# A change to a kernel

A Trainium2 kernel in Tile for eight cores. Each change is traced through the code before it is run; then its result is given, and at the end why.

## The inputs

From the reference program:

~~~python
kernel_name = 'mk_seq_postln_d2_jaxref_r8_f1b0a7'
~~~

The reference program's inputs, by name, type and shape, before any split over the cores:

~~~text
L0_attn_x: bfloat16 [8, 512, 128]
L0_attn_ln_w: bfloat16 [128]
L0_attn_ln_b: bfloat16 [128]
L0_attn_Wq: bfloat16 [128, 64]
L0_attn_Wk: bfloat16 [128, 64]
L0_attn_Wv: bfloat16 [128, 128]
L0_attn_gk_w1: bfloat16 [128, 16]
L0_attn_gk_w2: bfloat16 [16, 64]
L0_attn_gk_b2: bfloat16 [64]
L0_attn_Wg: bfloat16 [128, 128]
L0_attn_rms_w: bfloat16 [8]
L0_attn_Wo: bfloat16 [128, 128]
L0_attn_W1: bfloat16 [128, 256]
L0_attn_b1: bfloat16 [256]
L0_attn_W2: bfloat16 [256, 128]
L0_attn_b2: bfloat16 [128]
L0_ffn_router_w: bfloat16 [8, 128]
L0_ffn_experts_bias: bfloat16 [8]
L0_ffn_w1: bfloat16 [8, 128, 256]
L0_ffn_w3: bfloat16 [8, 128, 256]
L0_ffn_w2: bfloat16 [8, 256, 128]
L0_ffn_sw1: bfloat16 [1, 128, 256]
L0_ffn_sw3: bfloat16 [1, 128, 256]
L0_ffn_sw2: bfloat16 [1, 256, 128]
L1_attn_w_qkv: bfloat16 [384, 128]
L1_attn_w_fc: bfloat16 [128, 128]
L1_attn_b_fc: bfloat16 [128]
L1_attn_gamma: bfloat16 [128]
L1_attn_beta: bfloat16 [128]
L1_ffn_w1: bfloat16 [128, 512]
L1_ffn_b1: bfloat16 [512]
L1_ffn_w2: bfloat16 [512, 128]
L1_ffn_b2: bfloat16 [128]
~~~

## The kernel

This version passes the check below. Lines that stand in the diff are not repeated here, as marked.

~~~python
import numpy as np
from contextlib import ExitStack
from concourse import mybir
F32 = mybir.dt.float32
F16 = mybir.dt.float16
BF = mybir.dt.bfloat16
U32 = mybir.dt.uint32
I32 = mybir.dt.int32
A = mybir.AluOpType
AF = mybir.ActivationFunctionType
AX = mybir.AxisListType.X
EPS = 1e-5
# ... lines 13 to 26 stand in the diff
    out = outs[0]
    c16 = np.zeros((128, 520), np.float16)
    c16[:, :128] = np.eye(128)
    c16[:, 128:256] = 1.0
    c16[:, 256:264] = np.arange(8)
    c16[:, 264:392] = 0.5 * np.eye(128)
    c16[:, 392:520] = (np.eye(128) * 0x3F80).astype(np.uint16).view(np.float16)
    sel = np.zeros((2, 64, 4, 16, 8), np.float16)
    for h in range(16):
        for k in range(4):
            sel[:, h * 4 + k, k, h, :] = 1.0
    c16_d = nc.inline_tensor(c16, name="c16_const")
    sel_d = nc.inline_tensor(sel.reshape(128, 512), name="sel_const")
    with ExitStack() as es:
        es.enter_context(tc.block(schedule_with_timeline_sim=True))
        cp = es.enter_context(tc.sbuf_pool(name="const", bufs=1))
        wp = es.enter_context(tc.sbuf_pool(name="work", bufs=2))
        bk = [es.enter_context(tc.psum_pool(name=f"bank{i}", bufs=1)) for i in range(8)]
        G, U, M = (bk[0], bk[3]), (bk[1], bk[4]), (bk[2], bk[5])
        X = (bk[6], bk[7])
        def ct(shape, dt, name):
            return cp.tile(shape, dt, name=name)
        def ps(pool, name, shape=(128, 2, 256), dt=F32):
            return pool.tile(list(shape), dt, name=name, tag="t")
        def mm(o, l, r, start=False, stop=False):
            return PE.matmul(o, l, r, start=start, stop=stop, skip_group_check=True)
        x = ct([128, 2, 2, 128], BF, "x")
        xin = ins["L0_attn_x"][0].rearrange("(a p i) d -> p a i d", a=2, i=2)
        rows = ct([2, 128], BF, "rows")
        rows2 = ct([1, 128], BF, "rows2")
        b1r = ct([1, 256], BF, "b1r")
        fb1r = ct([1, 512], BF, "fb1r")
        sy, ac, po = nc.sync.dma_start, nc.scalar.dma_start, nc.gpsimd.dma_start
        c16t = ct([128, 520], F16, "c16t")
        def load(name, shape, src, eng=sy):
            t = ct(shape, BF, name)
            eng(out=t[:], in_=src)
            return t
        sy(out=x[:, 0], in_=xin[:, 0])
        ac(out=c16t[:], in_=c16_d[:])
        mhalf = ct([128, 2], F32, "mhalf")
        P.memset(mhalf[:], -0.5)
        sall = ct([128, 28, 9], F32, "sall")
        P.memset(sall[:, :, 6:8], 0.0)
        P.memset(sall[:, :, 8:9], 128 * EPS)
        stt = [sall[:, n, :] for n in range(28)]
        sqs = [ct([128, 32, 9], F32, f"sq{a}") for a in range(2)]
        for t in sqs:
            P.memset(t[:, :, 8:9], 8 * EPS * (0.5 / VS) ** -2)
        gw1 = load("gw1", [128, 16], ins["L0_attn_gk_w1"][:, :], po)
        gw2 = load("gw2", [16, 64], ins["L0_attn_gk_w2"][:, :], po)
        sy(out=x[:, 1], in_=xin[:, 1])
        sy(out=rows[0:1, :], in_=ins["L0_attn_ln_w"][None, :])
        ac(out=rows[1:2, :], in_=ins["L0_attn_ln_b"][None, :])
        gb2 = ct([1, 2, 64], BF, "gb2")
        sy(out=gb2[:], in_=ins["L0_attn_gk_b2"][None, None, :].to_broadcast([1, 2, 64]))
        wk = load("wk", [128, 64], ins["L0_attn_Wk"][:, :])
        wv = load("wv", [128, 128], ins["L0_attn_Wv"][:, :])
        selt = ct([128, 512], F16, "selt")
        sy(out=selt[:], in_=sel_d[:])
        wq = load("wq", [128, 64], ins["L0_attn_Wq"][:, :])
        wg = load("wg", [128, 128], ins["L0_attn_Wg"][:, :])
        wo = load("wo", [128, 128], ins["L0_attn_Wo"][:, :])
        sy(out=rows2[0:1, :].rearrange("p (a b) -> p a b", a=16),
           in_=ins["L0_attn_rms_w"][None, None, :].to_broadcast([1, 16, 8]))
        sy(out=b1r[:], in_=ins["L0_attn_b1"][None, :])
        w1 = load("w1", [128, 256], ins["L0_attn_W1"][:, :])
        w2 = load("w2", [128, 2, 128], ins["L0_attn_W2"].rearrange("(j p) d -> p j d", p=128))
        b2 = load("b2", [1, 128], ins["L0_attn_b2"][None, :])
        rw = load("rw", [8, 128], ins["L0_ffn_router_w"][:, :])
        eb = load("eb", [1, 8], ins["L0_ffn_experts_bias"][None, :])
        mw1 = ct([128, 9, 256], BF, "mw1")
        mw3 = ct([128, 9, 256], BF, "mw3")
        mw2 = ct([128, 9, 2, 128], BF, "mw2")
        sy(out=mw1[:, 8, :], in_=ins["L0_ffn_sw1"][0])
        sy(out=mw3[:, 8, :], in_=ins["L0_ffn_sw3"][0])
        sy(out=mw2[:, 8], in_=ins["L0_ffn_sw2"][0].rearrange("(j p) d -> p j d", p=128))
        for a in range(0, 8, 2):
            sy(out=mw1[:, a:a + 2, :], in_=ins["L0_ffn_w1"][a:a + 2].rearrange("e d h -> d e h"))
            sy(out=mw3[:, a:a + 2, :], in_=ins["L0_ffn_w3"][a:a + 2].rearrange("e d h -> d e h"))
            for e in (a, a + 1):
                sy(out=mw2[:, e], in_=ins["L0_ffn_w2"][e].rearrange("(j p) d -> p j d", p=128))
        wv1 = load("wv1", [128, 128], ins["L1_attn_w_qkv"][256:384, :])
        wfc = load("wfc", [128, 128], ins["L1_attn_w_fc"][:, :])
        bfc = load("bfc", [1, 128], ins["L1_attn_b_fc"][None, :])
        gam = load("gam", [128, 128], ins["L1_attn_gamma"][None, :].to_broadcast([128, 128]))
        bet = load("bet", [128, 128], ins["L1_attn_beta"][None, :].to_broadcast([128, 128]))
        fw1 = load("fw1", [128, 512], ins["L1_ffn_w1"][:, :])
        fw2 = load("fw2", [128, 4, 128], ins["L1_ffn_w2"].rearrange("(j p) d -> p j d", p=128))
        sy(out=fb1r[:], in_=ins["L1_ffn_b1"][None, :])
        fb2 = load("fb2", [1, 128], ins["L1_ffn_b2"][None, :])
        warm = ct([128, 2], F32, "warm")
        S.activation(warm[:], mhalf[:], AF.Softplus)
        ident, ones, iota8 = c16t[:, 0:128], c16t[:, 128:256], c16t[:, 256:264]
        half, identb = c16t[:, 264:392], c16t[:, 392:520].bitcast(BF)
        def act_table(f, dep):
            return S.activation(warm[:], dep, f)
        def order_after(later, earlier):
            tc.add_manual_dep(later.ins, earlier.ins.name,
                              mybir.DependencyInfo(mybir.DependencyClass.NoSync, mybir.DependencyReason.DATA),
                              reason="activation table order")
        def ln_stats(srcs, nm):
            mv = wp.tile([128, 2, 2], F32, name=nm + "mv", tag="mv", bufs=6)
            rs = wp.tile([128, 2], F32, name=nm + "rs", tag="rs", bufs=6)
            sts = [stt.pop() for _ in range(2)]
            for i in range(2):
                V.bn_stats(sts[i][:, 0:6], srcs[i])
            for i in range(2):
                V.bn_aggr(mv[:, i, :], sts[i])
            P.tensor_tensor(rs[:], mv[:, :, 1], mhalf[:], A.pow)
            return mv, rs
        def ln_apply(dst, srcs, mr):
            mv, rs = mr
            return [V.tensor_scalar(dst[i], srcs[i], mv[:, i, 0:1], rs[:, i:i + 1], A.subtract, A.mult)
                    for i in range(2)]
# ... lines 142 to 158 stand in the diff
        wos = ct([128, 128], F16, "wos")
        w1s = ct([128, 256], F16, "w1s")
        lbh = ct([128, 1], F16, "lbh")
# ... lines 162 to 168 stand in the diff
        S.copy(vec[:], vp[:])
        S.copy(lbh[:], vp[:, 1:2])
        for a in range(2):
            h = wp.tile([128, 2, 128], F16, name="h", tag="h")
            ln_apply([h[:, i, :] for i in range(2)], [x[:, a, i, :] for i in range(2)], mr[a])
            hs[a] = h
        for a in range(2):
            hT[a] = wp.tile([128, 256], F16, name="hT", tag="hT")
            tp = tp2(M[a], hs[a], "hTp")
            dst = hT[a][:].rearrange("d (p i) -> d i p", i=2)
            src = tp[:].rearrange("d (i p) -> d i p", i=2)
            if a == 0:
                S.activation(dst, src, AF.Identity, bias=lb, scale=lw)
            else:
                V.tensor_scalar(dst, src, lw, lb, A.mult, A.add)
            if a == 0:
                g1p = ps(G[1], "g1p", (16, 128), BF)
                PE.transpose(g1p[:], gw1[:], identb[:])
                g1t = ct([16, 128], BF, "g1t")
                S.copy(g1t[:], g1p[:])
                w12p = ps(U[1], "w12p", (128, 128))
                mm(w12p[:], g1t[:], gw2[:, None, :].to_broadcast([16, 2, 64]), True, True)
                w12 = ct([128, 128], F16, "w12")
                S.copy(w12[:], w12p[:])
        wke = ct([128, 4, 16, 8], BF, "wke")
        wqe = ct([128, 4, 16, 8], BF, "wqe")
        for w, we in ((wk, wke), (wq, wqe)):
            P.tensor_copy(we[:], w[:].rearrange("p (h k) -> p k h", k=4)[:, :, :, None].to_broadcast([128, 4, 16, 8]))
# ... lines 197 to 384 stand in the diff
            cp8 = ps(M[a], "cp8", (8, 256))
            for i in range(2):
                mm(cp8[:, i * 128:(i + 1) * 128], cw16[:, i, :], half, True, True)
            cwT = wp.tile([8, 256], F16, name="cwT", tag="cwT")
# ... lines 389 to 429 stand in the diff
            for j in range(2):
                for i in range(2):
# ... lines 432 to 572 stand in the diff
~~~

## The check

Each version is built for the chip and then run in the instruction-level simulator with its race detector on. The run must end, and the outputs must be finite and agree with the reference within bounds. A version can fail by a data race, a semaphore race, a deadlock, NaN or inf, wrong values, a read of memory that it has not written, or a refusal by the build. The simulator fills memory that was never written with NaN and refuses most reads of bytes that still belong to an earlier tile. Tile gives a tile its slot at its first write; tiles of one tag take their slots in the order in which the code first writes them, while other ready work may be reordered; a deadlock over slots is found when the kernel is built. The race detector takes semaphore waits and drains, with what follows from them, as order. Queue order serves between TensorE's matmuls and transposes, except in the row-tile case below; on another engine it does not order a compute instruction's write after an earlier compute instruction's read, whatever the distance. It also counts as data races, when nothing orders them, two engines on one PSUM bank and 32-partition quadrant, reads included; two matmuls from different row tiles of one tiling mode into one bank and quadrant; and two Pool instructions in which different Q7 cores both read or both write the same 16 partitions, the cores being counted from each operand's start partition. A wait on an engine's compute instruction covers its earlier compute instructions. Most reads of SBUF or PSUM bytes last written under another tensor's name are refused, padding included.

## Change 1, to the kernel above

~~~diff
--- before.py
+++ after.py
@@ -13,14 +13,6 @@
 VS = 1.0 / 16.0
 def input_shard_spec():
     return {"L0_attn_x": (("core_a", "core_b", "hbm"), None, None)}
-def interleave(gens):
-    live = list(gens)
-    while live:
-        for g in list(live):
-            try:
-                next(g)
-            except StopIteration:
-                live.remove(g)
 def kernel(tc, ins, outs):
     nc = tc.nc
     V, S, P, PE = nc.vector, nc.scalar, nc.gpsimd, nc.tensor
@@ -142,17 +134,13 @@
         def tp2(pool, src, nm):
             tp = ps(pool, nm, (128, 256), F16)
             for i in range(2):
-                late["tp"] = PE.transpose(tp[:, i * 128:(i + 1) * 128], src[:, i, :], ident)
+                PE.transpose(tp[:, i * 128:(i + 1) * 128], src[:, i, :], ident)
             return tp
-        def warm_pe(pool, lhs, n):
-            t = ps(pool, "warmup", (128, 512))
-            for _ in range(n):
-                mm(t[:], lhs, mw1[:, 0:2, :].rearrange("p a b -> p (a b)"), True, True)
         def flat(t):
             return t.rearrange("p i d -> p (i d)")
         late = {}
         gs = ct([128, 2, 256], F16, "gs")
-        state, xn, xT, cws, hT, vts, zps, avfs, hls = ([None, None] for _ in range(9))
+        xn, xT, hT, vts, avfs, hls = ([None, None] for _ in range(6))
         hs = [None, None]
         vec = ct([128, 2], F32, "vec")
         vec2 = ct([128, 1], F32, "vec2")
@@ -162,7 +150,6 @@
         r8 = float(np.sqrt(8.0))
         rwt = ct([128, 8], BF, "rwt")
         lw, lb = vec[:, 0:1], vec[:, 1:2]
-        xsp = {}
         mr = [ln_stats([x[:, a, i, :] for i in range(2)], "l1") for a in range(2)]
         vp = ps(X[0], "vp", (128, 2), BF)
         PE.transpose(vp[:], rows[:], identb[0:2, 0:2])
@@ -197,188 +184,260 @@
         for a in range(2):
             zp = ps(U[a], "zp", (128, 256))
             mm(zp[:], gb2[:].rearrange("p a b -> p (a b)"), ones[0:1, 0:1].to_broadcast([1, 256]), True)
-            zlast = mm(zp[:], w12[:], hT[a][:], False, True)
+            mm(zp[:], w12[:], hT[a][:], False, True)
             avfs[a] = ct([128, 256], F32, f"avf{a}")
-            lastsp = S.activation(avfs[a][:], zp[:], AF.Softplus, scale=-1.0)
-        for a in range(2):
+            S.activation(avfs[a][:], zp[:], AF.Softplus, scale=-1.0)
+        ET = mybir.EngineType
+        es.enter_context(tc.manual_schedule(engines={ET.DVE, ET.PE, ET.Activation, ET.Pool}))
+        def exps(a, eng):
             hls[a] = ct([128, 256], F16, f"hl{a}")
-            ei = S.activation(hls[a][:], avfs[a][:], AF.Exp, scale=-1.0 / 16.0)
-            if a == 0:
-                order_after(ei, lastsp)
+            S.activation(hls[a][:], avfs[a][:], AF.Exp, scale=-1.0 / 16.0)
             alo = ct([128, 256], F32, f"alo{a}")
-            ei = S.activation(alo[64:128, :], avfs[a][64:128, :], AF.Exp, scale=-1.0 / 16.0)
-            if a == 0:
-                order_after(ei, lastsp)
-            (V if a == 0 else P).tensor_tensor(hls[a][64:128, :], alo[64:128, :], hls[a][64:128, :], A.subtract)
-        for a in range(2):
+            S.activation(alo[64:128, :], avfs[a][64:128, :], AF.Exp, scale=-1.0 / 16.0)
+            return lambda: eng.tensor_tensor(hls[a][64:128, :], alo[64:128, :], hls[a][64:128, :], A.subtract)
+        def vproj(a):
             vps = ps(M[a], "vps", (128, 256))
-            vi = mm(vps[:], wv[:], hT[a][:], True, True)
-            if a == 0:
-                order_after(vi, zlast)
+            mm(vps[:], wv[:], hT[a][:], True, True)
             vts[a] = wp.tile([128, 256], F16, name="vt", tag="vt")
             V.tensor_scalar(vts[a][:], vps[:], VS, None, A.mult)
-        acc1 = [None, None]
-        def layer0(a):
-            hTa = hT[a]
-            kvs = []
+        kps, kts, kvs, qps, qts, aps, ops = {}, {}, {}, {}, {}, {}, {}
+        def qk_mm(dst, bank, nm, w, a, j):
+            t = ps(bank, nm)
+            for i in range(2):
+                mm(t[:, i, :], w[:, 2 * j + i].rearrange("p a b -> p (a b)"), hT[a][:], True, True)
+            dst[a, j] = t
+        def kp_mm(a, j):
+            qk_mm(kps, G[a], "kp", wke, a, j)
+        def qp_mm(a, j):
+            qk_mm(qps, M[a], "qp", wqe, a, j)
+        def evac(dst, src, a, j, nm):
+            t = wp.tile([128, 2, 256], F16, name=nm, tag=nm)
+            S.copy(t[:], src[a, j][:])
+            dst[a, j] = t
+        def kv_mul(eng, src, a, j):
+            kv = wp.tile([128, 2, 256], F16, name="kv", tag="kv", bufs=4)
+            eng.tensor_tensor(kv[:], src[a, j][:], vts[a][:, None, :].to_broadcast([128, 2, 256]), A.mult)
+            kvs[a, j] = kv
+        def ap_mm(a, j):
+            ap = ps((U[a], X[1])[j], "ap")
+            for i in range(2):
+                k = 2 * j + i
+                mm(ap[:, i, :], selt[:, k * 128:(k + 1) * 128], hls[a][:], True, True)
+            aps[a, j] = ap
+        sts = [ct([128, 4, 256], F16, f"state{a}") for a in range(2)]
+        pts = [ct([128, 4, 256], F16, f"pt{a}") for a in range(2)]
+        def scan(a, j, i):
+            k = 2 * j + i
+            V.tensor_tensor_scan(sts[a][:, k, :], aps[a, j][:, i, :], kvs[a, j][:, i, :],
+                                 0.0 if a == 0 else sts[0][:, k, 255:256], A.mult, A.add)
+        def pt_mul(eng, a, j):
+            eng.tensor_tensor(pts[a][:, 2 * j:2 * j + 2, :], qts[a, j][:], sts[a][:, 2 * j:2 * j + 2, :], A.mult)
+        def op_mm(a):
+            op = ps(U[a], "op", (128, 256))
+            for i in range(2):
+                for k in range(4):
+                    mm(op[:, i * 128:(i + 1) * 128], pts[a][:, k, i:256:2], ident, k == 0, k == 3)
+            ops[a] = op
+        def small_weights():
+            vp2 = ps(X[0], "vp2", (128, 1), BF)
+            PE.transpose(vp2[:], rows2[:], identb[0:1, 0:1])
+            V.tensor_scalar(vec2[:], vp2[:], r8, None, A.mult)
+            rwp = ps(X[0], "rwp", (128, 8), BF)
+            PE.transpose(rwp[:], rw[:], identb[0:8, 0:8])
+            V.tensor_copy(rwt[:], rwp[:])
+        vproj(0)
+        vproj(1)
+        kp_mm(0, 0)
+        qp_mm(0, 0)
+        kv_mul(V, kps, 0, 0)
+        kp_mm(1, 0)
+        qp_mm(1, 0)
+        small_weights()
+        lo_a = exps(0, V)
+        lo_b = exps(1, P)
+        lo_a()
+        kp_mm(0, 1)
+        kv_mul(V, kps, 0, 1)
+        evac(qts, qps, 0, 0, "qt")
+        ap_mm(0, 0)
+        ap_mm(0, 1)
+        lo_b()
+        evac(kts, kps, 1, 0, "kt")
+        qp_mm(0, 1)
+        scan(0, 0, 0)
+        scan(0, 0, 1)
+        kv_mul(P, kts, 1, 0)
+        kp_mm(1, 1)
+        evac(qts, qps, 0, 1, "qt")
+        gp = ps(G[0], "gp")
+        for b in range(2):
+            for i in range(2):
+                mm(gp[:, b, i * 128:(i + 1) * 128], hT[b][:, i:256:2], wg[:], True, True)
+        ap_mm(1, 0)
+        scan(0, 1, 0)
+        scan(0, 1, 1)
+        evac(kts, kps, 1, 1, "kt")
+        pt_mul(P, 0, 0)
+        kv_mul(P, kts, 1, 1)
+        evac(qts, qps, 1, 0, "qt1")
+        qp_mm(1, 1)
+        scan(1, 0, 0)
+        evac(qts, qps, 1, 1, "qt1")
+        pt_mul(V, 0, 1)
+        ap_mm(1, 1)
+        S.activation(gs[:], gp[:], AF.Silu)
+        scan(1, 0, 1)
+        op_mm(0)
+        acc1 = [ps(X[0], "acc1", (128, 2, 128)), None]
+        mm(flat(acc1[0][:]), ident, flat(x[:, 0]), True)
+        fps1 = [None, None]
+        def ffn_bias(a):
+            fp = ps(G[a], "fp")
             for j in range(2):
-                kp = ps(G[a], "kp")
-                for i in range(2):
-                    ki = mm(kp[:, i, :], wke[:, 2 * j + i].rearrange("p a b -> p (a b)"), hTa[:], True, True)
-                    if a == 0:
-                        order_after(ki, zlast)
-                kv = wp.tile([128, 2, 256], F16, name="kv", tag="kv", bufs=4)
-                vb = vts[a][:, None, :].to_broadcast([128, 2, 256])
-                if a == 0:
-                    V.tensor_tensor(kv[:], kp[:], vb, A.mult)
-                else:
-                    kt = wp.tile([128, 2, 256], F16, name="kt", tag="kt")
-                    late["kt"] = S.copy(kt[:], kp[:])
-                    P.tensor_tensor(kv[:], kt[:], vb, A.mult)
-                kvs.append(kv)
-            yield
-            st = wp.tile([128, 4, 256], F16, name="state", tag="state")
-            pt = wp.tile([128, 4, 256], F16, name="pt", tag="pt")
-            state[a] = st
-            for j in range(2):
-                ap = ps((U[a], X[1])[j], "ap")
-                for i in range(2):
-                    k = 2 * j + i
-                    mm(ap[:, i, :], selt[:, k * 128:(k + 1) * 128], hls[a][:], True, True)
-                qp = ps(M[a], "qp")
-                for i in range(2):
-                    k = 2 * j + i
-                    qi = mm(qp[:, i, :], wqe[:, k].rearrange("p a b -> p (a b)"), hTa[:], True, True)
-                    if a == 1 and j == 1:
-                        order_after(qi, late["op"])
-                qt = wp.tile([128, 2, 256], F16, name="qt", tag="qt")
-                S.copy(qt[:], qp[:])
-                for i in range(2):
-                    k = 2 * j + i
-                    V.tensor_tensor_scan(st[:, k, :], ap[:, i, :], kvs[j][:, i, :],
-                                         0.0 if a == 0 else state[0][:, k, 255:256], A.mult, A.add)
-                eng = P if j == 0 else V
-                eng.tensor_tensor(pt[:, 2 * j:2 * j + 2, :], qt[:], st[:, 2 * j:2 * j + 2, :], A.mult)
-            op = ps(U[a], "op", (128, 256))
-            for i in range(2):
-                for k in range(4):
-                    lastop = mm(op[:, i * 128:(i + 1) * 128], pt[:, k, i:256:2], ident, k == 0, k == 3)
-            late.setdefault("op", lastop)
-            yield
-            if a == 0:
-                gp = ps(G[0], "gp")
-                for b in range(2):
-                    for i in range(2):
-                        mm(gp[:, b, i * 128:(i + 1) * 128], hT[b][:, i:256:2], wg[:], True, True)
-                late["gs"] = S.activation(gs[:], gp[:], AF.Silu)
-                order_after(late["gs"], late["kt"])
-            sq = sqs[a]
-            S.activation(sq[:, :, 0:8], op[:].rearrange("p (h v) -> p h v", v=8), AF.Square)
+                mm(fp[:, j, :], w1[:, j * 128:(j + 1) * 128], lbh[:, 0:1].to_broadcast([128, 256]), j == 0)
+                mm(fp[:, j, :], b1r[:, j * 128:(j + 1) * 128], ones[0:1, 0:1].to_broadcast([1, 256]))
+            fps1[a] = fp
+        ogs, xrs, ys, ons = {}, {}, {}, {}
+        def rms_sq(a):
+            S.activation(sqs[a][:, :, 0:8], ops[a][:].rearrange("p (h v) -> p h v", v=8), AF.Square)
+        def rms_og(a):
             og = wp.tile([128, 256], F32, name="og", tag="og")
-            V.tensor_tensor(og[:], op[:], gs[:, a, :], A.mult)
+            V.tensor_tensor(og[:], ops[a][:], gs[:, a, :], A.mult)
+            ogs[a] = og
+        def rms_sum(a):
             xr = wp.tile([128, 32], F32, name="xr", tag="xr")
-            V.tensor_reduce(xr[:], sq[:], AX, A.add)
+            V.tensor_reduce(xr[:], sqs[a][:], AX, A.add)
             y = wp.tile([128, 32], F32, name="y", tag="y")
-            late["sqrt"] = S.activation(y[:], xr[:], AF.Sqrt)
+            S.activation(y[:], xr[:], AF.Sqrt)
+            ys[a] = y
+        def rms_on(a):
+            y = ys[a]
             V.reciprocal(y[:], y[:])
             on = wp.tile([128, 2, 128], F16, name="on", tag="on")
-            V.tensor_tensor(on[:].rearrange("p a (h v) -> p (a h) v", v=8), og[:].rearrange("p (h v) -> p h v", v=8),
+            V.tensor_tensor(on[:].rearrange("p a (h v) -> p (a h) v", v=8), ogs[a][:].rearrange("p (h v) -> p h v", v=8),
                             y[:, :, None].to_broadcast([128, 32, 8]), A.mult)
-            yield
-            acc1[a] = ps(X[a], "acc1", (128, 2, 128))
-            mm(flat(acc1[a][:]), ident, flat(x[:, a]), True)
-            tp = tp2(M[a], on, "onTp")
-            late.setdefault("onTp", late["tp"])
-            onT = wp.tile([128, 256], F16, name="onT", tag="onT")
-            S.copy(onT[:], tp[:])
+            ons[a] = on
+        def tp_copy(src, a, nm, eng):
+            tp = tp2(M[a], src, nm + "p")
+            t = wp.tile([128, 256], F16, name=nm, tag=nm)
+            (S.copy if eng is S else eng.tensor_copy)(t[:], tp[:])
+            return t
+        def views(t):
+            return [t[:, i, :] for i in range(2)]
+        def attn_out(a):
+            onT = tp_copy(ons[a], a, "onT", S)
             for i in range(2):
                 mm(acc1[a][:, i, :], onT[:, i * 128:(i + 1) * 128], wos[:], False, True)
-            if a == 1:
-                order_after(act_table(AF.Gelu, late["onT0"][:, 0:2]), late["sqrt"])
-            else:
-                late["onT0"] = onT
-            av = [acc1[a][:, i, :] for i in range(2)]
-            m2 = ln_stats(av, "l2")
-            fp = ps(G[a], "fp")
+            return onT
+        def ffn_in(a, m2):
+            h2 = wp.tile([128, 2, 128], F16, name="h2", tag="h2")
+            ln_apply(views(h2), views(acc1[a]), m2)
+            h2T = tp_copy(h2, a, "h2T", S)
             for j in range(2):
-                fi = mm(fp[:, j, :], w1[:, j * 128:(j + 1) * 128], lbh[:, 0:1].to_broadcast([128, 256]), j == 0)
-                order_after(fi, lastop if a == 0 else late["onTp"])
-                mm(fp[:, j, :], b1r[:, j * 128:(j + 1) * 128], ones[0:1, 0:1].to_broadcast([1, 256]))
-            yield
-            h2 = wp.tile([128, 2, 128], F16, name="h2", tag="h2")
-            ln_apply([h2[:, i, :] for i in range(2)], av, m2)
-            tp = tp2(M[a], h2, "h2p")
-            h2T = wp.tile([128, 256], F16, name="h2T", tag="h2T")
-            S.copy(h2T[:], tp[:])
+                mm(fps1[a][:, j, :], w1s[:, j * 128:(j + 1) * 128], h2T[:], False, True)
+            ge = wp.tile([128, 2, 256], F16, name="ge", tag="ge")
+            S.activation(ge[:], fps1[a][:], AF.Gelu)
             mm(flat(acc1[a][:]), ident, flat(x[:, a]))
             mm(flat(acc1[a][:]), ones[0:1, :], b2[:, None, :].to_broadcast([1, 2, 128]))
-            yield
-            ge = wp.tile([128, 2, 256], F16, name="ge", tag="ge")
-            for j in range(2):
-                mm(fp[:, j, :], w1s[:, j * 128:(j + 1) * 128], h2T[:], False, True)
-            S.activation(ge[:], fp[:], AF.Gelu)
+            return ge
+        def ffn_out(a, ge):
             for j in range(2):
                 for i in range(2):
                     mm(acc1[a][:, i, :], ge[:, j, i * 128:(i + 1) * 128], w2[:, j, :], False, j == 1)
-            if a == 1:
-                late["silu"] = act_table(AF.Silu, ge[:, 1, 0:2])
-            m3 = ln_stats(av, "l3")
-            yield
-            n = wp.tile([128, 2, 128], F16, name="xn", tag="xn")
-            xn[a] = n
-            late["xn", a] = ln_apply([n[:, i, :] for i in range(2)], av, m3)
-            tp = tp2(M[a], n, "xTp")
-            xTa = wp.tile([128, 256], F16, name="xT", tag="xT")
-            xT[a] = xTa
-            (V.tensor_copy if a == 0 else S.copy)(xTa[:], tp[:])
-            yield
-        def setup2():
-            vp2 = ps(M[1], "vp2", (128, 1), BF)
-            PE.transpose(vp2[:], rows2[:], identb[0:1, 0:1])
-            V.tensor_scalar(vec2[:], vp2[:], r8, None, A.mult)
-            S.activation(wos[:], wo[:], AF.Copy, scale=vec2[:, 0:1])
-            S.activation(w1s[:], w1[:], AF.Copy, scale=lw)
-            rwp = ps(M[1], "rwp", (128, 8), BF)
-            PE.transpose(rwp[:], rw[:], identb[0:8, 0:8])
-            V.tensor_copy(rwt[:], rwp[:])
-            yield
-        def lag(n, g):
-            for _ in range(n):
-                yield
-            yield from g
-        l0 = [layer0(0), layer0(1)]
-        next(l0[0]); next(l0[0]); next(l0[1]); next(l0[0]); next(l0[1])
-        next(setup2())
-        interleave([l0[0], l0[1]])
+        def xn_apply(a, m3):
+            xn[a] = wp.tile([128, 2, 128], F16, name="xn", tag="xn")
+            ln_apply(views(xn[a]), views(acc1[a]), m3)
+        P.tensor_tensor(wos[:], wo[:], vec2[:, 0:1].to_broadcast([128, 128]), A.mult)
+        P.tensor_tensor(w1s[:], w1[:], lw.to_broadcast([128, 256]), A.mult)
+        rms_sq(0)
+        ffn_bias(0)
+        scan(1, 1, 0)
+        pt_mul(P, 1, 0)
+        rms_og(0)
+        rms_sum(0)
+        scan(1, 1, 1)
+        pt_mul(V, 1, 1)
+        acc1[1] = ps(X[1], "acc1", (128, 2, 128))
+        mm(flat(acc1[1][:]), ident, flat(x[:, 1]), True)
+        op_mm(1)
+        rms_on(0)
+        onT0 = attn_out(0)
+        rms_sq(1)
+        rms_og(1)
+        rms_sum(1)
+        m2a = ln_stats(views(acc1[0]), "l2")
+        ffn_bias(1)
+        act_table(AF.Gelu, onT0[:, 0:2])
+        rms_on(1)
+        onT1 = attn_out(1)
+        mt = ct([128, 128], F16, "mt")
+        mtg = ct([128, 128], F16, "mtg")
+        mbar = ct([128, 1], F32, "mbar")
+        bc = ct([1, 128], F16, "bc")
+        bg = ct([1, 128], F16, "bg")
+        bbar = ct([1, 1], F32, "bbar")
+        gea = ffn_in(0, m2a)
+        V.tensor_reduce(bbar[:], bfc[:], AX, A.add)
+        V.tensor_scalar(bbar[:], bbar[:], 1.0 / 128, None, A.mult)
+        V.tensor_scalar(bc[:], bfc[:], bbar[:, 0:1], None, A.subtract)
+        m2b = ln_stats(views(acc1[1]), "l2")
+        ffn_out(0, gea)
+        geb = ffn_in(1, m2b)
+        m3a = ln_stats(views(acc1[0]), "l3")
+        ffn_out(1, geb)
+        silu_dep = geb[:, 1, 0:2]
+        wfp = ps(U[0], "wfp", (128, 128), BF)
+        PE.transpose(wfp[:], wfc[:], identb[:])
+        wft = ct([128, 128], BF, "wft")
+        S.copy(wft[:], wfp[:])
+        act_table(AF.Silu, silu_dep)
+        mtp = ps(U[0], "mtp", (128, 128))
+        mm(mtp[:], wv1[:], wft[:], True, True)
+        V.tensor_reduce(mbar[:], mtp[:], AX, A.add)
+        V.tensor_scalar(mbar[:], mbar[:], 1.0 / 128, None, A.mult)
+        V.tensor_scalar(mt[:], mtp[:], mbar[:, 0:1], None, A.subtract)
+        xn_apply(0, m3a)
+        xT[0] = tp_copy(xn[0], 0, "xT", V)
+        m3b = ln_stats(views(acc1[1]), "l3")
+        P.tensor_tensor(mtg[:], mt[:], gam[:], A.mult)
+        P.tensor_tensor(bg[:], bc[:], gam[0:1, :], A.mult)
         acc2 = [None, None]
+        cwb = [ct([128, 8, 256], F16, f"cwb{a}") for a in range(2)]
+        sgs, hhs, xss, ups, rt = {}, {}, {}, {}, {}
         def chain(key, inst):
             if key in late:
                 order_after(inst, late[key])
             late[key] = inst
-        def router(a):
+        def logits(a):
             lg = ps(M[a], "lg", (128, 2, 8))
             mm(lg[:].rearrange("p a b -> p (a b)"), ones[0:1, :], eb[:, None, :].to_broadcast([1, 2, 8]), True)
             for i in range(2):
-                late["lg", a] = mm(lg[:, i, :], xT[a][:, i * 128:(i + 1) * 128], rwt[:], False, True)
+                mm(lg[:, i, :], xT[a][:, i * 128:(i + 1) * 128], rwt[:], False, True)
             acc2[a] = ps(X[a], "acc2", (128, 2, 128))
             mm(flat(acc2[a][:]), ident, flat(xn[a][:]), True)
+            rt[a] = lg
+        def route1(a):
+            lg = rt[a]
             top = wp.tile([128, 2, 8], F32, name="top", tag="top")
             idx = wp.tile([128, 2, 8], U32, name="idx", tag="idx")
             for i in range(2):
                 V.max(top[:, i, :], lg[:, i, :])
-            for i in range(2):
-                V.max_index(idx[:, i, :], top[:, i, :], lg[:, i, :])
             df = wp.tile([128, 2, 1], F32, name="df", tag="df")
             V.tensor_tensor(df[:], top[:, :, 1:2], top[:, :, 0:1], A.subtract)
             th = wp.tile([128, 2, 1], F32, name="th", tag="th")
             S.activation(th[:], df[:], AF.Tanh, scale=0.5)
+            for i in range(2):
+                V.max_index(idx[:, i, :], top[:, i, :], lg[:, i, :])
             e12 = wp.tile([128, 2, 2, 8], F32, name="e12", tag="e12")
             for i in range(2):
                 V.tensor_tensor(e12[:, i], iota8[:, None, :].to_broadcast([128, 2, 8]), idx[:, i, 0:2, None].to_broadcast([128, 2, 8]), A.is_equal)
             sm = wp.tile([128, 2, 8], F32, name="sm", tag="sm")
-            si = V.tensor_tensor(sm[:], e12[:, :, 0, :], e12[:, :, 1, :], A.add)
+            V.tensor_tensor(sm[:], e12[:, :, 0, :], e12[:, :, 1, :], A.add)
             dd = wp.tile([128, 2, 8], F32, name="dd", tag="dd")
             V.tensor_tensor(dd[:], e12[:, :, 1, :], e12[:, :, 0, :], A.subtract)
+            rt[a] = (sm, dd, th)
+        def route2(a):
+            sm, dd, th = rt[a]
             V.tensor_tensor(dd[:], dd[:], th[:].to_broadcast([128, 2, 8]), A.mult)
             cw16 = wp.tile([128, 2, 8], F16, name="cw16", tag="cw16")
             V.tensor_tensor(cw16[:], dd[:], sm[:], A.add)
@@ -389,41 +448,40 @@
             V.tensor_copy(cwT[:], cp8[:])
             for e in range(8):
                 chain("cwb", sy(out=cwb[a][:, e, :], in_=cwT[e:e + 1, None, :].to_broadcast([1, 128, 256])))
-        cwb = [ct([128, 8, 256], F16, f"cwb{a}") for a in range(2)]
-        sgs, hhs, xss = {}, {}, {}
-        def gate(a, e, bank):
+        gbanks = [G[0], U[1], G[1]]
+        def gate(a, e):
+            bank = gbanks.pop(0)
+            gbanks.append(bank)
             gp = ps(bank, "mg")
             for j in range(2):
-                gi = mm(gp[:, j, :], mw1[:, e, j * 128:(j + 1) * 128], xT[a][:], True, True)
-                if e == 8:
-                    order_after(gi, late["lg", a])
+                mm(gp[:, j, :], mw1[:, e, j * 128:(j + 1) * 128], xT[a][:], True, True)
             sg = ct([128, 2, 256], F16, f"sg{a}{e}")
-            si = S.activation(sg[:], gp[:], AF.Silu)
-            if a == 0:
-                order_after(si, late["silu"])
+            S.activation(sg[:], gp[:], AF.Silu)
             sgs[a, e] = sg
-            late["sg"] = sg
-        def scale_x(a, e):
+        def scale_x(a, e, eng):
             xs = ct([128, 256], F16, f"xs{a}{e}")
-            chain("xs", P.tensor_tensor(xs[:], xT[a][:], cwb[a][:, e, :], A.mult))
+            eng.tensor_tensor(xs[:], xT[a][:], cwb[a][:, e, :], A.mult)
             xss[a, e] = xs
-        def up_hh(a, e, bank, evac=False):
-            up = ps(bank, "mu")
+        def up(a, e, bank):
+            t = ps(bank, "mu")
             src = xT[a] if e == 8 else xss[a, e]
             for j in range(2):
-                mm(up[:, j, :], mw3[:, e, j * 128:(j + 1) * 128], src[:], True, True)
+                mm(t[:, j, :], mw3[:, e, j * 128:(j + 1) * 128], src[:], True, True)
+            ups[a, e] = t
+        def hid(a, e, mode=0):
+            t, sg = ups[a, e], sgs[a, e]
             hh = wp.tile([128, 2, 256], F16, name="hh", tag="hh", bufs=5)
-            if evac == 2:
+            if mode == 2:
                 ut = wp.tile([128, 256], F16, name="ut2", tag="ut2")
-                S.copy(ut[:], up[:, 1, :])
-                V.tensor_tensor(hh[:, 0, :], up[:, 0, :], sgs[a, e][:, 0, :], A.mult)
-                V.tensor_tensor(hh[:, 1, :], ut[:], sgs[a, e][:, 1, :], A.mult)
-            elif evac:
+                S.copy(ut[:], t[:, 1, :])
+                V.tensor_tensor(hh[:, 0, :], t[:, 0, :], sg[:, 0, :], A.mult)
+                V.tensor_tensor(hh[:, 1, :], ut[:], sg[:, 1, :], A.mult)
+            elif mode == 1:
                 ut = wp.tile([128, 2, 256], F16, name="ut", tag="ut", bufs=3)
-                S.copy(ut[:], up[:])
-                chain("hh", V.tensor_tensor(hh[:], ut[:], sgs[a, e][:], A.mult))
+                S.copy(ut[:], t[:])
+                V.tensor_tensor(hh[:], ut[:], sg[:], A.mult)
             else:
-                chain("hh", V.tensor_tensor(hh[:], up[:], sgs[a, e][:], A.mult))
+                V.tensor_tensor(hh[:], t[:], sg[:], A.mult)
             hhs[a, e] = hh
         def down(a, e):
             hh = hhs[a, e]
@@ -432,141 +490,169 @@
                     mm(acc2[a][:, i, :], hh[:, j, i * 128:(i + 1) * 128], mw2[:, e, j, :], False, e == 7 and j == 1)
         x2 = [wp.tile([128, 2, 128], F16, name="x2", tag="x2") for _ in range(2)]
         x2b = [wp.tile([128, 2, 128], F16, name="x2b", tag="x2b") for _ in range(2)]
-        with tc.high_priority():
-            router(0)
-        gate(0, 8, G[0])
-        up_hh(0, 8, U[0])
+        x2g = [wp.tile([128, 2, 128], F16, name="x2g", tag="x2g") for _ in range(2)]
+        logits(0)
+        gate(0, 8)
+        up(0, 8, U[0])
+        route1(0)
+        gate(0, 0)
+        xn_apply(1, m3b)
+        gate(0, 1)
+        route2(0)
+        xT[1] = tp_copy(xn[1], 1, "xT", V)
+        gate(0, 2)
+        hid(0, 8)
+        logits(1)
+        gate(0, 3)
+        route1(1)
+        gate(1, 8)
+        down(0, 8)
+        up(1, 8, U[0])
+        gate(0, 4)
+        route2(1)
+        gate(0, 5)
+        hid(1, 8)
+        gate(0, 6)
+        down(1, 8)
+        gate(0, 7)
+        gate(1, 0)
+        pool_xs = lambda a, e: scale_x(a, e, V if e % 2 == 1 and (a, e) != (1, 7) else P)
+        ub = (M[0], U[0], M[1])
         for e in range(8):
-            gate(0, e, (U[1], G[0])[e % 2])
-        with tc.high_priority():
-            router(1)
-        for e in range(8):
-            scale_x(0, e)
-        gate(1, 8, G[1])
-        up_hh(1, 8, U[0])
-        down(0, 8)
-        down(1, 8)
-        ub = (M[0], U[0], M[1])
-        gb = (G[1], U[1], G[0])
-        for e in range(8):
-            up_hh(0, e, ub[e % 3])
-            gate(1, e, gb[e % 3])
+            pool_xs(0, e)
+            up(0, e, ub[e % 3])
+            if e < 7:
+                gate(1, e + 1)
+            hid(0, e, 1 if e > 5 else 0)
             if e:
                 down(0, e - 1)
+        m4 = [None, None]
+        act_table(AF.Gelu, sgs[1, 7][:, 0, 0:2])
+        def x2_apply(a):
+            ln_apply(views(x2[a]), views(acc2[a]), m4[a])
+        def x2_pool(dst, a, w, op):
+            P.tensor_tensor(dst[a][:], x2[a][:], w[:, None, :].to_broadcast([128, 2, 128]), op)
+        ub = (U[0], M[1], M[0], G[1], U[1])
         for e in range(8):
-            scale_x(1, e)
-        wfp = ps(G[0], "wfp", (128, 128), BF)
-        PE.transpose(wfp[:], wfc[:], identb[:])
-        wft = ct([128, 128], BF, "wft")
-        S.copy(wft[:], wfp[:])
-        mtp = ps(G[0], "mtp", (128, 128))
-        mm(mtp[:], wv1[:], wft[:], True, True)
-        mt = ct([128, 128], F16, "mt")
-        S.copy(mt[:], mtp[:])
-        ET = mybir.EngineType
-        es.enter_context(tc.manual_schedule(engines={ET.DVE, ET.PE, ET.Activation, ET.Pool}))
-        def x2_apply(a):
-            ln_apply([x2[a][:, i, :] for i in range(2)], [acc2[a][:, i, :] for i in range(2)], m4[a])
-        m4 = [None, None]
-        ub = (U[0], M[1], M[0], G[1], U[1])
-        act_table(AF.Gelu, late["sg"][:, 0, 0:2])
-        for e in range(8):
-            up_hh(1, e, ub[e % 5], 2 if e == 7 else e % 4 != 3)
+            pool_xs(1, e)
+            up(1, e, ub[e % 5])
             if e == 0:
                 down(0, 7)
-            if e == 1:
-                m4[0] = ln_stats([acc2[0][:, i, :] for i in range(2)], "l4")
-            if e == 4:
+            if e == 2:
+                m4[0] = ln_stats(views(acc2[0]), "l4")
+            hid(1, e, 1 + (e == 7))
+            if e == 5:
                 x2_apply(0)
             if e > 2:
                 down(1, e - 3)
+        x2_pool(x2g, 0, gam, A.mult)
+        x2_pool(x2b, 0, bet, A.add)
         for e in range(5, 8):
             down(1, e)
-        m4[1] = ln_stats([acc2[1][:, i, :] for i in range(2)], "l4")
+        m4[1] = ln_stats(views(acc2[1]), "l4")
+        sbp = ps(G[0], "sbp", (128, 128))
+        acc3 = [ps(X[0], "acc3", (128, 2, 128)), None]
+        accg = [ps(M[0], "accg", (128, 2, 128)), None]
+        for i in range(2):
+            mm(sbp[:], x2[0][:, i, :], ones, i == 0)
+        def acc_init(a):
+            if a:
+                acc3[a] = ps(X[a], "acc3", (128, 2, 128))
+                accg[a] = ps(M[a], "accg", (128, 2, 128))
+            mm(flat(acc3[a][:]), ident, flat(x2[a][:]), True)
+            mm(flat(acc3[a][:]), ones[0:1, :], bc[:, None, :].to_broadcast([1, 2, 128]))
+        def accg_init(a):
+            mm(flat(accg[a][:]), ident, flat(x2g[a][:]), True)
+            mm(flat(accg[a][:]), ones[0:1, :], bg[:, None, :].to_broadcast([1, 2, 128]))
+        def attn_add(acc, w):
+            for i in range(2):
+                mm(acc[:, i, :], sb[:], w[:], False, True)
+        acc_init(0)
+        accg_init(0)
         x2_apply(1)
-        for a in range(2):
-            P.tensor_tensor(x2b[a][:], x2[a][:], bet[:, None, :].to_broadcast([128, 2, 128]), A.add)
-        acc3 = [None, None]
-        sbp = ps(M[1], "sbp", (128, 128))
-        for a in range(2):
-            for i in range(2):
-                mm(sbp[:], x2[a][:, i, :], ones, a + i == 0, a + i == 2)
-            acc3[a] = ps(X[a], "acc3", (128, 2, 128))
-            mm(flat(acc3[a][:]), ident, flat(x2[a][:]), True)
-            mm(acc3[a][:], ones[0:1, :], bfc[:, None, :].to_broadcast([1, 2, 128]))
-            if a == 0:
-                warm_pe(M[0], ident, 5)
+        for i in range(2):
+            mm(sbp[:], x2[1][:, i, :], ones, False, i == 1)
         sb = ct([128, 128], F16, "sb")
         S.copy(sb[:], sbp[:])
+        x2_pool(x2g, 1, gam, A.mult)
+        acc_init(1)
         for a in range(2):
-            for i in range(2):
-                mm(acc3[a][:, i, :], sb[:], mt[:], False, True)
-        fpss = []
+            attn_add(acc3[a], mt)
+        attn_add(accg[0], mtg)
+        fpss = [[None, None], [None, None]]
+        def ffn2_bias(a, jj):
+            fp = ps((G, U)[jj][a], "fp2")
+            for i in range(2):
+                j = 2 * jj + i
+                mm(fp[:, i, :], fb1r[:, j * 128:(j + 1) * 128], ones[0:1, 0:1].to_broadcast([1, 256]), i == 0)
+            fpss[a][jj] = fp
+        accg_init(1)
+        attn_add(accg[1], mtg)
         for a in range(2):
-            fps = []
             for jj in range(2):
-                fp = ps((G, U)[jj][a], "fp2")
-                for i in range(2):
-                    j = 2 * jj + i
-                    mm(fp[:, i, :], fb1r[:, j * 128:(j + 1) * 128], ones[0:1, 0:1].to_broadcast([1, 256]), i == 0)
-                fps.append(fp)
-            fpss.append(fps)
-        warm_pe(M[0], ident, 13)
+                ffn2_bias(a, jj)
         mine = [ct([128, 256], BF, f"mine{a}") for a in range(2)]
         every = [ct([128, 8, 256], BF, f"every{a}") for a in range(2)]
         oview = out.rearrange("r (a p i) d -> a p r (i d)", a=2, i=2)
         h6 = [wp.tile([128, 2, 128], F16, name="h6", tag="h6") for _ in range(2)]
         x3s = [wp.tile([128, 2, 128], F16, name="x3", tag="x3") for _ in range(2)]
-        us = [wp.tile([128, 2, 128], F16, name="u5", tag="u5") for _ in range(2)]
-        def tail(a, cc):
-            av = [acc3[a][:, i, :] for i in range(2)]
-            mv, rs = ln_stats(av, "l5")
-            yield
-            for i in range(2):
-                V.scalar_tensor_tensor(us[a][:, i, :], av[i], mv[:, i, 0:1], gam[:], A.subtract, A.mult)
-            yield
-            for i in range(2):
-                V.scalar_tensor_tensor(h6[a][:, i, :], us[a][:, i, :], rs[:, i:i + 1], x2b[a][:, i, :], A.mult, A.add)
-            yield
-            hv = [h6[a][:, i, :] for i in range(2)]
-            m6 = ln_stats(hv, "l6")
-            yield
-            x3 = x3s[a]
-            acc4 = ps(X[a], "acc4", (128, 2, 128))
-            mm(acc4[:], ones[0:1, :], fb2[:, None, :].to_broadcast([1, 2, 128]), True)
-            ln_apply([x3[:, i, :] for i in range(2)], hv, m6)
-            tp = tp2(M[a], x3, "x3p")
-            x3T = wp.tile([128, 256], F16, name="x3T", tag="x3T")
-            if a == 0:
-                S.copy(x3T[:], tp[:])
-            else:
-                V.tensor_copy(x3T[:], tp[:])
-            yield
-            ge = wp.tile([128, 4, 256], F16, name="ge2", tag="ge2")
-            fps = fpss[a]
-            for j in range(4):
-                mm(fps[j // 2][:, j % 2, :], fw1[:, j * 128:(j + 1) * 128], x3T[:], False, True)
-            mm(flat(acc4[:]), ident, flat(x3[:]))
-            yield
-            for jj in range(2):
-                S.activation(ge[:, 2 * jj:2 * jj + 2, :], fps[jj][:], AF.Gelu)
-                for j in (2 * jj, 2 * jj + 1):
-                    for i in range(2):
-                        mm(acc4[:, i, :], ge[:, j, i * 128:(i + 1) * 128], fw2[:, j, :], False, j == 3)
-            yield
-            av = [acc4[:, i, :] for i in range(2)]
-            m7 = ln_stats(av, "l7")
-            yield
+        acc4 = [None, None]
+        x3Ts, ges = [None, None], [None, None]
+        def h6_make(a, rs):
+            for i in range(2):
+                V.scalar_tensor_tensor(h6[a][:, i, :], accg[a][:, i, :], rs[:, i:i + 1], x2b[a][:, i, :], A.mult, A.add)
+        def x3_make(a, m6):
+            acc4[a] = ps(X[a], "acc4", (128, 2, 128))
+            mm(acc4[a][:], ones[0:1, :], fb2[:, None, :].to_broadcast([1, 2, 128]), True)
+            ln_apply(views(x3s[a]), views(h6[a]), m6)
+        def ffn2_in(a, jj):
+            for j in (2 * jj, 2 * jj + 1):
+                mm(fpss[a][jj][:, j % 2, :], fw1[:, j * 128:(j + 1) * 128], x3Ts[a][:], False, True)
+        def gelu2(a, jj):
+            if jj == 0:
+                ges[a] = wp.tile([128, 4, 256], F16, name="ge2", tag="ge2")
+            S.activation(ges[a][:, 2 * jj:2 * jj + 2, :], fpss[a][jj][:], AF.Gelu)
+        def ffn2_out(a, jj):
+            for j in (2 * jj, 2 * jj + 1):
+                for i in range(2):
+                    mm(acc4[a][:, i, :], ges[a][:, j, i * 128:(i + 1) * 128], fw2[:, j, :], False, j == 3)
+        def finish(a, m7, cc):
             mv, rs = m7
+            av = views(acc4[a])
             for i in range(2):
                 V.tensor_scalar(mine[a][:, i * 128:(i + 1) * 128], av[i], mv[:, i, 0:1], rs[:, i:i + 1], A.subtract, A.mult)
                 ev = every[a][:, :, i * 128:(i + 1) * 128]
                 cc.remote_dma_broadcast_einops(ev, mine[a][:, i * 128:(i + 1) * 128], remote_sem=cc.sems[2 * a + i], repeat="R p f -> S p R f")
                 cc.wait_inc(cc.sems[2 * a + i], 16, acquire=[ev])
-            yield
         with tc.collective(replica_groups=[list(range(8))], shared_outs=[every[0][:], every[1][:]], sems=4) as cc:
-            g = [tail(0, cc), tail(1, cc)]
-            for c in "AABAABBABABABABABAB":
-                next(g["AB".index(c)], None)
+            m5a = ln_stats(views(acc3[0]), "l5")
+            m5b = ln_stats(views(acc3[1]), "l5")
+            x2_pool(x2b, 1, bet, A.add)
+            h6_make(0, m5a[1])
+            m6a = ln_stats(views(h6[0]), "l6")
+            h6_make(1, m5b[1])
+            m6b = ln_stats(views(h6[1]), "l6")
+            x3_make(0, m6a)
+            x3Ts[0] = tp_copy(x3s[0], 0, "x3T", S)
+            ffn2_in(0, 0)
+            gelu2(0, 0)
+            ffn2_in(0, 1)
+            gelu2(0, 1)
+            mm(flat(acc4[0][:]), ident, flat(x3s[0][:]))
+            x3_make(1, m6b)
+            x3Ts[1] = tp_copy(x3s[1], 1, "x3T", V)
+            ffn2_in(1, 0)
+            gelu2(1, 0)
+            ffn2_out(0, 0)
+            ffn2_in(1, 1)
+            gelu2(1, 1)
+            ffn2_out(0, 1)
+            mm(flat(acc4[1][:]), ident, flat(x3s[1][:]))
+            m7a = ln_stats(views(acc4[0]), "l7")
+            ffn2_out(1, 0)
+            ffn2_out(1, 1)
+            finish(0, m7a, cc)
+            m7b = ln_stats(views(acc4[1]), "l7")
+            finish(1, m7b, cc)
         for a in range(2):
             nc.sync.dma_start(out=oview[a], in_=every[a][:])
~~~

### Trace

1. The diff by hunk.
   - Hunk 1 removes `interleave`.
   - Hunk 2 drops `warm_pe` and `late["tp"]`, and shrinks the state lists.
   - Hunk 3 drops `xsp`.
   - Hunk 4 moves `manual_schedule` to just after the softplus, so DVE, PE, Activation and Pool run in written order from there. Layer 0 becomes straight-line helpers on banks G, U, M, X. New tiles are `qt1`, `state{a}`/`pt{a}` as constants, `mtg`, `mbar`, `bc`, `bg` and `bbar`. `mt` is now centred.
   - Hunk 5 rotates gates over `gbanks = [G[0], U[1], G[1]]`, and splits `up` from `hid`.
   - Hunk 6 adds `x2g` and `accg` (bank M), drops `us`, and writes out the tail.

2. Every PSUM pool has one slot, so with fixed order a bank's next first write must not precede, on PE, work that the release of the old tile depends on. Does layer 0 form a cycle?
   - G[0]: `kp(0,0)` is released by V's `kv_mul(V, kps, 0, 0)`, written before `kp_mm(0, 1)`. `kp(0,1)` goes to V, then `gp`, which Silu frees before `ffn_bias(0)`.
   - G[1]: `g1p`, then `kp(1,0)`, freed by `evac(kts, kps, 1, 0, "kt")` before `kp_mm(1, 1)`, whose evac precedes `ffn_bias(1)`.
   - M[0]: `vps`, freed by V's `vts`, then `qp(0,0)`, freed by its evac before `qp_mm(0, 1)`, which is evacuated before `onTp`. M[1] matches: `evac(qts, qps, 1, 0, "qt1")` stands before `qp_mm(1, 1)`.
   - U[0]: `zp`, `ap(0,0)` (two scans), `op`, written after those scans. U[1]: `zp`, `ap(1,0)`, `op_mm(1)` after `scan(1, 0, 1)`.
   - X[1]: `ap(0,1)`, whose scans precede `ap_mm(1, 1)`; its scans precede `acc1[1]`. X[0]: `vp`, `vp2`, `rwp`, `acc1[0]`, each copied out first.
   
   Every releasing reader stands above the next writer, so no wait points forward.

3. SBUF tags of layer 0. `kv` has 4 slots and exactly four tiles. `kt`, `qt` and `qt1` have two slots and two tiles each. `sts` and `pts` are separate constants. `scan(1, 0, 0)` takes `sts[0][:, 0, 255:256]`, written by `scan(0, 0, 1-…)`'s sibling with k=0. To be precise: k = 2j+i, so that writer is `scan(0, 0, 0)`; for k=3 it is `scan(0, 1, 1)`, above `scan(1, 1, 1)`. Read after write in every case.

4. Could `exps`, split into Act work and a deferred lambda, leave `hls` half-made? `lo_a()` runs before `ap_mm(0, 0)`, `lo_b()` before `ap_mm(1, 0)`. Both operands start at partition 64, the same as the output. The Pool version is the only Pool access to `hls[1]` and `alo[1]`.

5. Operand legality. The Trainium skill's PSUM page bars GpSimd from PSUM. New Pool work reads `kts`, `vts`, `qts`, `sts`, `wo`, `vec2`, `w1`, `vec`, `mt`, `gam`, `bc`, `x2` and `bet`, all SBUF. V takes at most one PSUM tensor: `kps` with `vts`, `ap` with `kv`, `accg` with `x2b`, `mtp` alone. Reductions `bbar` and `mbar` are F32. `vec2` is written in `small_weights()` before `wos`; `rwt` before `logits`.

6. Statistics slots: `stt` holds 28, popped two per `ln_stats`. Calls are l1 to l7, twice each: 14 × 2 = 28, so none runs out. `mv` and `rs` have 6 slots; l4's first is the seventh and reuses l1's, long read.

7. FFN of layer 0. `fps1` starts with `j == 0`, clearing the bank; the second half's columns have clear bits and overwrite. `acc1` starts once over the whole tile. The residual matmuls in `ffn_in` come after `ln_apply(views(h2), views(acc1[a]), m2)`, a write after a read that Tile orders. No later `start` hits an open group in the same bank.

8. U[0] next takes `wfp`, copied to `wft`, then `mtp`. `mtp` is read by the reduce and by `mt`, both on V before `up(0, 8, U[0])`'s wait matters: V reaches `mt` ahead of `route1(0)`. That closes.

9. Gates by bank: (0,8) G0, (0,0) U1, (0,1) G1, (0,2) G0, (0,3) U1, (1,8) G1, (0,4) G0, (0,5) U1, (0,6) G1, (0,7) G0, (1,0) U1; in the loop (1,1) G1 … (1,7) G1. Each Silu is written directly after its gate, so reuse three gates later always finds a preceding release. `logits(1)` needs `xT[1]`, made just above; `gate(1, 8)` follows.

10. `hh` has 5 slots, with indices (0,8)=0, (1,8)=1, (0,e)=2+e, (1,e)=10+e. `hid(0,5)` (7) needs `down(0,0)`, issued at e=1. `hid(1,0)` (10) needs (0,3), issued at e=4. `hid(1,5)` (15) needs `down(1,0)`, issued at e=3; `hid(1,7)` needs (1,2), issued at e=5. `ut` has 3 slots and V consumes it at once. No cycle.

11. `up` banks: first loop M0, U0, M1 in turn, ending with e=7 on U0; `hid(0, 7, 1)` copies it out before `up(1, 0, U[0])`. In the second loop G1 at e=3 follows gate (1,7)'s Silu, and U1 at e=4 follows gate (1,6). `scale_x` reads `cwb`, filled by the `sy` DMAs; SP is outside the manual order and for their data those DMAs need only `cwT`.

12. Is the new algebra equal? Old: `(acc3 - mean)*gam*rs + x2b`. New: `accg*rs + x2b`, with `accg = x2*gam + bg + sb·mtg`. The mean term vanishes only if x2, `mt` rows and `bc` have zero mean over the features. x2 is a normalized row; `mt` subtracts `mbar` along the free (output) axis; `bc` subtracts `bbar`. `gam` multiplies the same axis. What remains is F16 rounding, small.

13. Tail banks. `accg[0]` on M0 follows `hid(1,7)` (7%5=2 is M0), written earlier; `accg[1]` on M1 follows e=6. `sbp` on G0 follows gate (1,5), and its copy precedes `ffn2_bias(0, 0)`. `x3Tp` on M[a] follows `h6_make(a)`, and `acc4` on X[a] follows the l5 statistics. `x2g[1]` and `x2b[1]` are written before `accg_init(1)` and `h6_make(1)`.

14. Could `finish(0, …)` with `wait_inc` ahead of `m7b` hang? The old string "AABAABBABABABABABAB" gives A its ninth step before B's eighth, so that order is the old one. Each core sends before waiting.

15. Space: the additions are `qt1` 2 KiB, `x2g` 1 KiB and small constants, with `u5` removed. Growth is small.

16. Weighing: no forward wait, unwritten read or illegal operand was found. The riskiest new access is `accg` in M with its skipped mean; `V.tensor_scalar(mt[:], mtp[:], mbar[:, 0:1], None, A.subtract)` and the earlier `hid(1, e, 1 + (e == 7))` close it. The forecast is that the version should pass.

Verdict before the run: it passes the check (chance of passing: 82 in 100).

### Result

The version passed the check.

## Why change 1 passed

A near version deadlocked:

~~~text
concourse.bass_interp.DeadlockException: Deadlock detected!
Tile mu_556 (needed by I-557, InstMatmult from kernel.py::44) is waiting for a slot of tag 't' of pool 'bank1' (bufs=1); all of that tag's slots are held by mtp_514.
If the tiles on a line above must be live at the same time, raise bufs= for their tag or give some of them another tag.
Core 0, ins I-558, InstMatmult from kernel.py::44 deadlocked waiting for instruction I-557, InstMatmult from kernel.py::44 to start in instruction I-558
Core 0, ins I-577, InstMatmult from kernel.py::44 deadlocked waiting for instruction I-558, InstMatmult from kernel.py::44 to start in instruction I-577
[cut]
~~~

From that version to this one:

~~~diff
--- before.py
+++ after.py
@@ -371,5 +371,14 @@
         rms_on(1)
         onT1 = attn_out(1)
+        mt = ct([128, 128], F16, "mt")
+        mtg = ct([128, 128], F16, "mtg")
+        mbar = ct([128, 1], F32, "mbar")
+        bc = ct([1, 128], F16, "bc")
+        bg = ct([1, 128], F16, "bg")
+        bbar = ct([1, 1], F32, "bbar")
         gea = ffn_in(0, m2a)
+        V.tensor_reduce(bbar[:], bfc[:], AX, A.add)
+        V.tensor_scalar(bbar[:], bbar[:], 1.0 / 128, None, A.mult)
+        V.tensor_scalar(bc[:], bfc[:], bbar[:, 0:1], None, A.subtract)
         m2b = ln_stats(views(acc1[1]), "l2")
         ffn_out(0, gea)
@@ -385,22 +394,12 @@
         mtp = ps(U[0], "mtp", (128, 128))
         mm(mtp[:], wv1[:], wft[:], True, True)
+        V.tensor_reduce(mbar[:], mtp[:], AX, A.add)
+        V.tensor_scalar(mbar[:], mbar[:], 1.0 / 128, None, A.mult)
+        V.tensor_scalar(mt[:], mtp[:], mbar[:, 0:1], None, A.subtract)
         xn_apply(0, m3a)
         xT[0] = tp_copy(xn[0], 0, "xT", V)
         m3b = ln_stats(views(acc1[1]), "l3")
-        mt = ct([128, 128], F16, "mt")
-        mtg = ct([128, 128], F16, "mtg")
-        mbar = ct([128, 1], F32, "mbar")
-        bc = ct([1, 128], F16, "bc")
-        bg = ct([1, 128], F16, "bg")
-        bbar = ct([1, 1], F32, "bbar")
-        def center_weights():
-            V.tensor_reduce(mbar[:], mtp[:], AX, A.add)
-            V.tensor_scalar(mbar[:], mbar[:], 1.0 / 128, None, A.mult)
-            V.tensor_scalar(mt[:], mtp[:], mbar[:, 0:1], None, A.subtract)
-            V.tensor_reduce(bbar[:], bfc[:], AX, A.add)
-            V.tensor_scalar(bbar[:], bbar[:], 1.0 / 128, None, A.mult)
-            V.tensor_scalar(bc[:], bfc[:], bbar[:, 0:1], None, A.subtract)
-            P.tensor_tensor(mtg[:], mt[:], gam[:], A.mult)
-            P.tensor_tensor(bg[:], bc[:], gam[0:1, :], A.mult)
+        P.tensor_tensor(mtg[:], mt[:], gam[:], A.mult)
+        P.tensor_tensor(bg[:], bc[:], gam[0:1, :], A.mult)
         acc2 = [None, None]
         cwb = [ct([128, 8, 256], F16, f"cwb{a}") for a in range(2)]
@@ -512,5 +511,4 @@
         gate(0, 4)
         route2(1)
-        center_weights()
         gate(0, 5)
         hid(1, 8)
~~~

The tightest place is U[0], which is `bank1` with `bufs=1`. It passes from `mtp` straight to the tile of `up(0, 8, U[0])`. Since `manual_schedule` holds PE and DVE to written order, every reader of `mtp` must stand on V before any V work that needs PE to get past that `up`. The lines that keep this right are `V.tensor_reduce(mbar[:], mtp[:], AX, A.add)` and `V.tensor_scalar(mt[:], mtp[:], mbar[:, 0:1], None, A.subtract)`, placed directly after the matmul into `mtp` and ahead of `xn_apply(0, m3a)`.

The near version kept both reads in `center_weights()`, called after `route2(1)`. Its message says `mu_556`, first written by I-557, waits for a slot of `bank1` held by `mtp_514`; that is the tile of `up(0, 8, U[0])`, the next tile written in that bank after `mtp`. PE stops there. V cannot reach `center_weights()`: it stops already in `route2(0)`, whose `V.tensor_copy(cwT[:], cp8[:])` needs matmuls queued on PE behind that `up`. Further on, `hid(0, 8)` reads that very tile, and `route1(1)` needs `logits(1)`, also queued on PE behind it. So `mtp` is never released. The slot rule comes from the message and `bufs=1`; the cycle comes from the written order in the code. The build found the deadlock, so no program reached a chip.

The trace in hindsight. The forecast was right. Step 8 decided it: it saw that `mtp`'s V readers come ahead of `route1(0)`, which is exactly what the near version lacked. Step 16 named `accg` as the riskiest access, though the line it quoted, the write of `mt`, is the one that also frees U[0].

Recounted and confirmed: 14 × 2 = 28 statistics slots, the gate rotation, the `hh` reuse indices, and the old schedule's ninth A step before its eighth B step. In step 14 the firmer closing fact is that `wait_inc` only declares the count and holds no engine.

The pass settles, for the simulator, the `accg` algebra in step 12 and the bank hand-overs in steps 2, 9, 11 and 13. Chip behaviour: not run.

To carry over. When engines are fixed to written order and a PSUM pool has one slot, check that every reader of the old tile is written before any work on its engine that depends on the next tile's writer or on what is queued behind that writer.
